# A change to a kernel

A Trainium2 kernel in raw Bass. Each change is traced through the code before it is run; then its result is given, and at the end why.

## The inputs

The reference program's inputs, by name, type and shape:

~~~text
x: float32 [8, 512, 256]
condB_zX: float32 [8]
condB_zY: float32 [8]
condB_zR: float32 [8]
itok_B_0_2: int32 [8]
L0_ffn_router_weight: float32 [256, 8]
L0_ffn_gate_up_proj: float32 [8, 256, 512]
L0_ffn_gate_up_proj_bias: float32 [8, 512]
L0_ffn_down_proj: float32 [8, 256, 256]
L0_ffn_down_proj_bias: float32 [8, 256]
L1_cond_W1: float32 [256, 64]
L1_cond_b1: float32 [64]
L1_cond_v: float32 [64]
L1_ffn_kernel: bfloat16 [256, 256]
L1_ffn_input_scale: float32 [1]
L1_ffn_kernel_scale: float32 [1]
L1_ffn_bias: bfloat16 [256]
~~~

## The kernel

This version passes the check below. Parts that the changes do not touch are left out, as marked.

~~~python
from contextlib import ExitStack
import concourse.bass as bass
from concourse import mybir
ALU = mybir.AluOpType
ACT = mybir.ActivationFunctionType
AX = mybir.AxisListType
F32 = mybir.dt.float32
F32R = mybir.dt.float32r
BF16 = mybir.dt.bfloat16
I32 = mybir.dt.int32
U32 = mybir.dt.uint32
P = 128
ALPHA, LIMIT = 1.702, 7.0
NEG = -1.0e30
EXPONENT_BITS = 0x7F800000
FP8_LEAST_NORMAL = 2.0 ** -6
FP8_GRID = 1.5 * 2.0 ** 20
ROW_BIG = 1.0e6
def later(n, s, k, unroll, count):
    if isinstance(n, int) and n == count - 1:
        return None
    return n + 1, (s + 1) % unroll, k + (1 if s == unroll - 1 else 0)
def steps_peeled(eng, count, unroll, step):
    last = count // unroll - 1
    for n in range(2 * unroll):
        step(n, n % unroll, n // unroll)
    with eng.Fori(2, last) as k:
        for s in range(unroll):
            step(k * unroll + s, s, k)
    for s in range(unroll):
        step(last * unroll + s, s, last)
    return last
def ds(i, n=1):
    return bass.ds(i, n)
def wait_count(eng, semaphore, count):
    if not isinstance(count, int) or count > 0:
        eng.wait_ge(semaphore, count)
def wait_alone(eng, semaphore, count, passed, passed_count):
    eng.wait_ge(passed, passed_count)
    eng.wait_ge(semaphore, count)
def steps(eng, count, unroll, step):
    for n in range(2 * unroll):
        step(n, n % unroll, n // unroll)
    with eng.Fori(2, count // unroll) as k:
        for s in range(unroll):
            step(k * unroll + s, s, k)
def earlier(n, s, k, back, unroll):
    if isinstance(n, int) and n < back:
        return None
    return n - back, (s - back) % unroll, k - (1 if s < back else 0)
def adaln_ffn_kernel(nc, x, zx, zy, zr, kinds, router_w, gate_up_w, gate_up_b, down_w, down_b,
                     w1, b1, v, ffn_k, in_scale, k_scale, ffn_b, out):
    B, S, H = x.shape
    E = router_w.shape[1]
    I = down_w.shape[1]
    A = w1.shape[1]
    F = ffn_k.shape[1]
    GU = 2 * I
    TB = S // P
    NT = B * TB
    KH, KI = H // P, I // P
    assert B == E and H == I == F == 256 and TB == 4 and B % 2 == 0
    UNROLL = 4
    MOST = (2 * B * S - E) // P + E
    NB = -(-MOST // UNROLL) * UNROLL
    T = B * S
    GT = 8
    MW = 2 * S - P
    x_v = x.rearrange("b (t p) h -> b p t h", p=P)
    out_v = out.rearrange("b (t p) h -> b p t h", p=P)
    gate_up_v = gate_up_w.rearrange("e (k p) f -> e p k f", p=P)
    down_v = down_w.rearrange("e (k p) h -> e p k h", p=P)
    u_rows = nc.dram_tensor("u_rows", [T, H], F32).ap()
    y_rows = nc.dram_tensor("y_rows", [2 * T, H], F32).ap()
    u_v = u_rows.rearrange("(b t p) h -> b p t h", p=P, t=TB)
    y_v = y_rows.rearrange("(c b t p) h -> c b p t h", p=P, t=TB, b=B)
    score_rows = nc.dram_tensor("score_rows", [B, S], F32).ap()
    max_rows = nc.dram_tensor("max_rows", [B, S], F32).ap()
    with ExitStack() as ctx:
        def sem(name):
            return ctx.enter_context(nc.semaphore(name))
        def memory(scope):
            return lambda name, shape, dt=F32: scope.enter_context(nc.sbuf_tensor(name, shape, dt))
        bank = [ctx.enter_context(nc.psum_tensor(f"bank{i}", [P, 512], F32)) for i in range(8)]
        sb = memory(ctx)
        X = sb("X", [P, NT, H + 1])
        tok_w = sb("tok_w", [P, 2, NT])
        ident = sb("ident", [P, P])
        with ExitStack() as ab:
# ... lines 90 to 92 left out
            dn_hi = sb("dn_hi", [P, E, KI, H], F32R)
            dn_lo = sb("dn_lo", [P, E, KI, H], F32R)
            gu_bias = sb("gu_bias", [2, 2, E, I], F32R)
            dn_bias = sb("dn_bias", [2, E, H], F32R)
            ones2 = sb("ones2", [2, P], F32R)
# ... lines 98 to 100 left out
            with ExitStack() as a:
                sb = memory(a)
                x_hi = sb("x_hi", [P, 2, TB, H], F32R)
                x_lo = sb("x_lo", [P, 2, TB, H], F32R)
                flow = sb("flow", [P, 2, TB, H])
                pair = sb("pair", [P, TB, H])
                uT = sb("uT", [P, KH, S])
                raw_gu = sb("raw_gu", [P, KH, GU])
                raw_dn = sb("raw_dn", [P, KI, H])
                raw_gb = sb("raw_gb", [P, E * GU // P])
                raw_db = sb("raw_db", [P, E * H // P])
                flat_gb = sb("flat_gb", [P, 2, E * GU // P], F32R)
                flat_db = sb("flat_db", [P, 2, E * H // P], F32R)
                diff_f = uT[:].rearrange("p k s -> p (k s)")[:, 0:5 * P].rearrange("p (m c) -> p m c", c=P)
                diff = sb("diff", [P, 5, P], F32R)
                above = sb("above", [P, P], BF16)
                ones_b = sb("ones_b", [P, P], BF16)
                zs = sb("zs", [P, 5, B])
                router_sb = sb("router_sb", [P, KH, E])
                logits = sb("logits", [P, TB, E])
                best = sb("best", [P, TB, 8])
                best_i = sb("best_i", [P, TB, 8], U32)
                top = sb("top", [P, NT, 2])
                top_i = sb("top_i", [P, NT, 2])
                expert_f = sb("expert_f", [P, E])
                pick = sb("pick", [P, 2, E, NT])
                picked = sb("picked", [P, E, NT], BF16)
                follow = sb("follow", [P, E, NT])
                totals = sb("totals", [P, E, NT])
                upto = sb("upto", [P, E, NT])
                ends = sb("ends", [P, 6, E])
                ends_i = sb("ends_i", [P, 2, E], I32)
                slot_i = sb("slot_i", [P, 3, 2, NT], I32)
                slot_q = sb("slot_q", [P, 2, NT])
                slot_b = sb("slot_b", [P, 2, NT])
                column_i = sb("column_i", [P, P], I32)
# ... lines 137 to 139 left out
                is_b_of = flow_row[:, 0:2 * GT * NB].bitcast(BF16).rearrange(
                    "p (d g v n) -> p d g v n", d=2, g=GT, v=2)
                is_b = flow_row[:, 2 * GT * NB:3 * GT * NB].bitcast(BF16).rearrange(
                    "p (d g n) -> p d g n", d=2, g=GT)
                tile_no = sb("tile_no", [P, 2 * NT], BF16)
                row_one = sb("row_one", [P, 1])
                pair_no = sb("pair_no", [P, 4, NB])
                row_i = sb("row_i", [P, 1], I32)
                row_f = sb("row_f", [P, 1])
                slot_f = sb("slot_f", [P, 2, NT])
                odds = sb("odds", [P, 3, NT])
                blk_i = sb("blk_i", [1, NB], I32)
                blk_f = sb("blk_f", [1, NB])
# ... lines 153 to 167 left out
        sb = memory(ctx)
# ... lines 169 to 208 left out
        pool_const = sem("pool_const")
        diff_step = sem("diff_step")
        z_loaded = sem("z_loaded")
        router_loaded = sem("router_loaded")
        z_step = sem("z_step")
        x_loaded = [sem(f"x_loaded{i}") for i in range(2)]
        w_loaded = sem("w_loaded")
        matrix_ready = sem("matrix_ready")
        x_hi_ready = sem("x_hi_ready")
        x_lo_ready = sem("x_lo_ready")
        flow_ready = sem("flow_ready")
        lap_ready = sem("lap_ready")
        pair_ready = sem("pair_ready")
# ... lines 222 to 226 left out
        logits_psum = sem("logits_psum")
        logits_ready = sem("logits_ready")
        best_step = sem("best_step")
        index_step = sem("index_step")
        top_ready = sem("top_ready")
        hi_ready = sem("hi_ready")
        raw_used = sem("raw_used")
        bias_loaded = sem("bias_loaded")
        bias_step = sem("bias_step")
        bias_placed = sem("bias_placed")
        route_step = sem("route_step")
        picked_ready = sem("picked_ready")
        ranks_ready = sem("ranks_ready")
# ... lines 240 to 300 left out
        ZX, ZY, ZR, ZRN, SLOPE = range(5)
# ... lines 302 to 304 left out
        rank_bank = bank[7][:, 0:E * NT].rearrange("p (e t) -> p e t", t=NT)
        total_bank = bank[1][:, 0:E * NT].rearrange("p (e t) -> p e t", t=NT)
        turn_bank = bank[0][:, 0:2 * NB].rearrange("p (v n) -> p v n", v=2)
        W_DMAS, BIAS_DMAS, PLACE_DMAS = 2, 2, 6
        MIDDLE, FIRST, LAST, BEFORE, AFTER = range(5)
        N_CONST_A = 9
        DIFF_STEPS = 14
        N_Z = 9
        C_DMAS = 9
        GROUPS = 2 * NT // GT
        block = ctx.enter_context(nc.Block())
        @block.sync
        def _(sp):
            for i, z in enumerate((zx, zy, zr)):
                sp.dma_start(zs[:, i, :], z.partition_broadcast(P)).then_inc(z_loaded, 16)
            sp.dma_start(router_sb[:], router_w.rearrange("(k p) e -> p k e", p=P)).then_inc(router_loaded, 16)
            sp.dma_start(raw_gb[:], gate_up_b.rearrange("e (a f) -> (e a) f", a=P // E)).then_inc(bias_loaded, 16)
            sp.dma_start(raw_db[:], down_b.rearrange("e (a f) -> (e a) f", a=P // E)).then_inc(bias_loaded, 16)
            def load(n, s, k):
                sp.dma_start(X[:, ds(n * TB, TB), 0:H],
                             x_v[ds(n)].rearrange("b p t h -> (b p) t h")).then_inc(x_loaded[s], 16)
                wait_count(sp, raw_used, 2 * n)
                sp.dma_start(raw_gu[:], gate_up_v[ds(n)].rearrange("e p k f -> (e p) k f")).then_inc(w_loaded, 16)
                sp.dma_start(raw_dn[:], down_v[ds(n)].rearrange("e p k h -> (e p) k h")).then_inc(w_loaded, 16)
            steps(sp, B, 2, load)
            sp.wait_ge(bias_step, 5)
            for half in range(2):
                for two in range(2):
                    part = E * GU // P // 2
                    sp.dma_start(gu_bias[half:half + 1, two].bitcast(F32).rearrange("r e i -> r (e i)"),
# ... lines 335 to 338 left out
            for s in range(UNROLL):
                sp.wait_ge(outs_stored[s], 16 * (NB // UNROLL))
            for dst, src in ((w1_sb[:], w1.rearrange("(k p) a -> p k a", p=P)),
                             (b1_sb[:], b1.rearrange("(a o) -> a o", o=1)),
# ... lines 343 to 348 left out
                             (bias_f[:], ffn_b.partition_broadcast(P))):
                sp.dma_start(dst, src).then_inc(c_loaded, 16)
            def load_y(n, s, k):
                wait_count(sp, mixed, n - 1)
                for c in range(2):
                    sp.dma_start(picks[:, s, c], y_v[c, ds(n)].rearrange("b p t h -> (b p) t h")).then_inc(y_loaded[s], 16)
                if (last := earlier(n, s, k, 1, 2)) is not None:
                    keep(*last)
            def keep(n, s, k):
                sp.wait_ge(xT_psum, 2 * n + 2)
                sp.dma_start(X[:, ds(n * TB, TB), 0:H], mix[:, s]).then_inc(mixed_kept[s], 16)
                sp.wait_ge(row_ready, n + 1)
                sp.dma_start(score_rows[ds(n), :], score_row[0:1, s, :]).then_inc(row_stored[s], 16)
            steps(sp, B, 2, load_y)
            keep(B - 1, 1, 0)
            for s in range(2):
                sp.wait_ge(row_stored[s], 16 * (B // 2))
            sp.dma_start(scores[:], score_rows).then_inc(scores_loaded, 16)
            sp.wait_ge(max_ready, 1)
            sp.dma_start(max_rows, row_max[:]).then_inc(max_stored, 16)
            sp.wait_ge(max_stored, 16)
            def spread_max(n, s, k):
                wait_count(sp, expo_ready, TB * (n - 1))
                sp.dma_start(neg_max[:, s, :],
                             max_rows[ds(n), :].rearrange("b s -> (b s)").partition_broadcast(P)).then_inc(max_loaded[s], 16)
            steps(sp, B, 2, spread_max)
        @block.gpsimd
        def _(pool):
            pool.memset(ident[:], 0.0).then_inc(pool_const, 1)
            pool.memset(diff_f, 0.0).then_inc(diff_step, 1)
            pool.memset(ones_b[:], 1.0).then_inc(pool_const, 1)
            pool.iota(column_i[:], [[1, P]], base=0, channel_multiplier=0).then_inc(pool_const, 1)
            pool.iota(slot_i[:, 2], [[NT, 2], [1, NT]], base=0, channel_multiplier=0).then_inc(pool_const, 1)
            pool.iota(row_i[:], [[0, 1]], base=0, channel_multiplier=1).then_inc(pool_const, 1)
            pool.iota(blk_i[:], [[P, NB]], base=0, channel_multiplier=0).then_inc(pool_const, 1)
# ... lines 384 to 402 left out
            def step_a(n, s, k):
                xn = X[:, ds(n * TB, TB), :]
                pool.wait_ge(x_hi_ready, n + 1)
                pool.tensor_tensor(x_lo[:, s], xn[:, :, 0:H], x_hi[:, s].bitcast(F32),
                                   ALU.subtract).then_inc(x_lo_ready, 1)
                wait_count(pool, flow_step, 2 * n)
                pool.tensor_tensor(pair[:, :, 1:H - 1], xn[:, :, 0:H - 2], xn[:, :, 2:H],
                                   ALU.add).then_inc(pair_ready, 1)
                pool.tensor_tensor(pair[:, :, 0:H:H - 1], xn[:, :, 1:H - 1:H - 3], xn[:, :, 1:H - 1:H - 3],
                                   ALU.add).then_inc(pair_ready, 1)
                pool.wait_ge(hi_ready, 2 * n + 2)
                pool.tensor_tensor(dn_lo[:, ds(n)].rearrange("p e k h -> p (e k) h"), raw_dn[:],
                                   dn_hi[:, ds(n)].bitcast(F32).rearrange("p e k h -> p (e k) h"),
                                   ALU.subtract).then_inc(raw_used, 1)
            steps(pool, B, 2, step_a)
            for g in range(GROUPS):
                pool.wait_ge(is_b_ready, 2 * g + 1)
                wait_count(pool, turned, g - 1)
                pool.tensor_tensor(is_b_of[:, g % 2, :, 1, :], is_b[:, g % 2],
                                   tile_no[:, g * GT:(g + 1) * GT].unsqueeze(2).broadcast_to([P, GT, NB]),
                                   ALU.mult).then_inc(is_b_tile, 1)
            pool.wait_ge(slots_ready, 2)
            for s in range(2):
                pool.wait_ge(u_kept[s], 16 * (B // 2))
            AHEAD = 2 * UNROLL
# ... lines 428 to 454 left out
            def step_c(n, s, k):
                if (last := earlier(n, s, k, 1, 2)) is not None:
                    add_bias(*last)
                pool.wait_ge(grid_ready, n + 1)
                pool.tensor_tensor(scaled[:], scaled[:], grid[:], ALU.add).then_inc(lifted, 1)
                pool.wait_ge(lifted, n + 1)
                wait_count(pool, quantT_psum, n)
                pool.tensor_tensor(quant[:], scaled[:], grid[:], ALU.subtract).then_inc(quant_ready, 1)
            def add_bias(n, s, k):
                pool.wait_ge(ffn_ready, 2 * n + 2)
                wait_count(pool, result_ready, n)
                pool.tensor_tensor(ffn_sum[:], ffn[:], bias_f[:].unsqueeze(1).broadcast_to([P, TB, F]),
                                   ALU.add).then_inc(ffn_sum_ready, 1)
# ... lines 468 to 470 left out
        def _(a):
            def step_a(n, s, k):
                a.wait_ge(x_loaded[s], 16 * (k + 1))
                wait_count(a, lap_ready, 2 * (n - 1))
                xn = X[:, ds(n * TB, TB), 0:H]
                a.activation(x_hi[:, s], xn, ACT.Copy).then_inc(x_hi_ready, 1)
                if not (isinstance(n, int) and n < 2):
                    a.wait_ge(u_kept[s], 16 * k)
                    a.wait_ge(uT_psum, 2 * n - 2)
                a.activation(flow[:, s], xn, ACT.Identity, scale=zs[:, ZRN, ds(n)],
                             bias=zs[:, SLOPE, ds(n)]).then_inc(flow_ready, 1)
                a.wait_ge(w_loaded, 16 * W_DMAS * (n + 1))
                a.activation(gu_hi[:, ds(n)].rearrange("p e k (two i) -> p (e k) two i", two=2),
                             raw_gu[:].rearrange("p k (i two) -> p k two i", two=2), ACT.Copy).then_inc(hi_ready, 1)
                a.activation(dn_hi[:, ds(n)].rearrange("p e k h -> p (e k) h"), raw_dn[:],
                             ACT.Copy).then_inc(hi_ready, 1)
                if (last := earlier(n, s, k, 1, 2)) is not None:
                    transposed(*last)
            def transposed(n, s, k):
                a.wait_ge(u_ready, n + 1)
                a.dma_start(u_v[ds(n)].rearrange("b p t h -> (b p) t h"), flow[:, s]).then_inc(u_kept[s], 16)
                wait_count(a, logits_psum, n)
                for half in range(KH):
                    a.wait_ge(uT_psum, 2 * n + half + 1)
                    a.activation(uT[:, half], uT_bank[half][:], ACT.Copy).then_inc(uT_ready, 1)
            a.wait_ge(z_step, 2)
            steps(a, B, 2, step_a)
            transposed(B - 1, 1, 0)
# ... lines 499 to 501 left out
            def rows_rounded(n, s, k):
                d = s % 2
                a.wait_ge(rowT_psum, n + 1)
                a.activation(rowT_hi[:, d], bank[2 + d][:, 0:KH * P].rearrange("p (k n) -> p k n", k=KH),
                             ACT.Copy).then_inc(rowT_hi_ready, 1)
            def step_b(n, s, k):
                if (last := earlier(n, s, k, 2, UNROLL)) is not None:
                    transposed_act(*last)
                if (after := later(n, s, k, UNROLL, NB)) is not None:
                    rows_rounded(*after)
                if (last := earlier(n, s, k, 3, UNROLL)) is not None:
                    finish_down(*last)
                activate(n, s, k)
            def activate(n, s, k):
                a.wait_ge(gate_ready, n + 1)
                a.activation(tanh[:, s % 2], gate[:, s % 2], ACT.Tanh, scale=ALPHA).then_inc(tanh_ready, 1)
            def transposed_act(n, s, k):
                a.wait_ge(actT_psum, n + 1)
                a.activation(actT_hi[:, s % 2],
                             bank[4 + s % 2][:, 0:KI * P].rearrange("p (k n) -> p k n", k=KI),
                             ACT.Copy).then_inc(actT_hi_ready, 1)
            def finish_down(n, s, k):
                a.wait_ge(down_psum, n + 1)
                if not (isinstance(n, int) and n < UNROLL):
                    a.wait_ge(outs_stored[s], 16 * k)
                a.activation(outs[:, s, :], bank[6 + s % 2][:, 0:H], ACT.Copy).then_inc(outs_ready, 1)
            rows_rounded(0, 0, 0)
            K = steps_peeled(a, NB, UNROLL, step_b)
# ... lines 530 to 535 left out
            def scores_of(n, s, k):
                for half in range(KH):
                    a.wait_ge(xT_psum, 2 * n + half + 1)
                    wait_count(a, hidden_psum, n)
                    a.activation(xT[:, half], bank[half][:], ACT.Copy).then_inc(xT_ready, 1)
                a.wait_ge(hidden_psum, n + 1)
                wait_count(a, score_psum, n)
                a.activation(hidden[:], bank[2][0:A, :], ACT.Tanh, bias=b1_sb[:, 0:1]).then_inc(hidden_ready, 1)
            steps(a, B, 2, scores_of)
            def pool_of(n, s, k):
                for l in range(TB):
                    a.wait_ge(expo_ready, TB * n + l + 1)
                    wait_count(a, pool_psum, TB * (n - 1))
                    a.activation(probs[:, s, l], expo[:, l % 2], ACT.Exp,
                                 bias=score_col[:, l, ds(n)]).then_inc(probs_ready, 1)
                if (last := earlier(n, s, k, 1, 2)) is not None:
                    finish(*last)
                if (last := earlier(n, s, k, 2, 2)) is not None:
                    store(*last)
            def finish(n, s, k):
                a.wait_ge(quantT_psum, n + 1)
                wait_count(a, ffn_psum, 2 * n)
                a.activation(quantT[:], bank[4][:].bitcast(BF16).rearrange("p (k n) -> p k n", k=KH),
                             ACT.Copy).then_inc(quantT_ready, 1)
                wait_count(a, ffn_sum_ready, n)
                for g in range(2):
                    a.wait_ge(ffn_psum, 2 * n + g + 1)
                    a.activation(ffn[:, 2 * g:2 * g + 2, :], bank[5 + g][:].rearrange("p (t f) -> p t f", f=F),
                                 ACT.Copy, scale=scales[:, 2:3]).then_inc(ffn_ready, 1)
            def store(n, s, k):
                a.wait_ge(result_ready, n + 1)
                a.dma_start(out_v[ds(n)].rearrange("b p t h -> (b p) t h"), result[:, s]).then_inc(result_stored[s], 16)
# ... lines 568 to 574 left out
        def _(pe):
# ... lines 576 to 594 left out
            def u_transposed(n, s, k):
                pe.wait_ge(u_ready, n + 1)
                wait_count(pe, uT_ready, 2 * n)
                for half in range(KH):
                    for t in range(TB):
                        mm = pe.transpose(uT_bank[half][:, t * P:(t + 1) * P],
                                          flow[:, s, t, half * P:(half + 1) * P], ident[:])
                    mm.then_inc(uT_psum, 1)
            def route(n, s, k):
                wait_count(pe, logits_ready, n)
                pe.wait_ge(uT_ready, 2 * n + 2)
                for t in range(TB):
                    for half in range(KH):
                        mm = pe.matmul(logit_bank[:, t, :], uT[:, half, t * P:(t + 1) * P], router_sb[:, half, :],
                                       start=(half == 0), stop=(half == KH - 1))
                mm.then_inc(logits_psum, 1)
            pe.wait_ge(pool_const, N_CONST_A)
            pe.wait_ge(matrix_ready, 1)
            pe.wait_ge(router_loaded, 16)
            steps(pe, B, 2, step_a)
            route(B - 2, 0, 0)
            u_transposed(B - 1, 1, 0)
            route(B - 1, 1, 0)
            pe.wait_ge(picked_ready, 1)
            pe.matmul(rank_bank, above[:], picked[:], start=True, stop=True)
            pe.matmul(total_bank, ones_b[:], picked[:], start=True, stop=True).then_inc(ranks_ready, 1)
            for g in range(GROUPS):
                pe.wait_ge(is_q_ready, g + 1)
                pe.wait_ge(is_b_ready, 2 * g + 2)
                pe.wait_ge(is_b_tile, g + 1)
                for j in range(GT):
                    mm = pe.matmul(turn_bank, is_q[:, g % 2, j, :], is_b_of[:, g % 2, j],
                                   start=(g == 0 and j == 0), stop=(g == GROUPS - 1 and j == GT - 1))
                mm.then_inc(turned, 1)
            def rows_transposed(n, s, k):
                pe.wait_ge(rows_loaded[s], 16 * (k + 1))
                for half in range(KH):
                    mm = pe.transpose(bank[2 + s % 2][:, half * P:(half + 1) * P],
                                      rows[:, s, half * P:(half + 1) * P], ident[:])
                mm.then_inc(rowT_psum, 1)
            def split_product(acc, hi, lo, w_hi, w_lo, bias, expert, parts):
                pe.matmul(acc, ones2[:], bias, start=True, stop=False)
                for part in range(parts):
                    for left, right in ((hi, w_hi), (lo, w_hi), (hi, w_lo)):
                        mm = pe.matmul(acc, left[:, part, :],
                                       right[:, ds(expert), part, :].rearrange("p e f -> p (e f)"),
                                       start=False, stop=(part == parts - 1 and right is w_lo))
                return mm
            def gate_up(n, s, k, expert):
                d = s % 2
                pe.wait_ge(rowT_lo_ready, n + 1)
                split_product(bank[d][:], rowT_hi[:, d], rowT_lo[:, d], gu_hi, gu_lo,
                              gu_bias[:, :, ds(expert), :].rearrange("r two e i -> r two (e i)"), expert, KH).then_inc(gu_psum, 1)
            def act_transposed(n, s, k):
                d = s % 2
                pe.wait_ge(act_ready, n + 1)
                for half in range(KI):
                    mm = pe.transpose(bank[4 + d][:, half * P:(half + 1) * P],
                                      act[:, d, half * P:(half + 1) * P], ident[:])
                mm.then_inc(actT_psum, 1)
            def down(n, s, k, expert):
                d = s % 2
                pe.wait_ge(actT_lo_ready, n + 1)
                split_product(bank[6 + d][:, 0:H], actT_hi[:, d], actT_lo[:, d], dn_hi, dn_lo,
                              dn_bias[:, ds(expert), :].rearrange("r e h -> r (e h)"), expert, KI).then_inc(down_psum, 1)
            def expert_of(n):
                return pe.value_load(block_expert[0:1, ds(n)], min_val=0, max_val=E - 1)
            def step_b(n, s, k):
                expert = expert_of(n)
                if (last := earlier(n, s, k, 3, UNROLL)) is not None:
                    down(*last, expert_of(last[0]))
                if (last := earlier(n, s, k, 2, UNROLL)) is not None:
                    act_transposed(*last)
                if (after := later(n, s, k, UNROLL, NB)) is not None:
                    rows_transposed(*after)
                gate_up(n, s, k, expert)
# ... lines 671 to 674 left out
            K = steps_peeled(pe, NB, UNROLL, step_b)
# ... lines 676 to 705 left out
            def pool_of(n, s, k):
                pe.wait_ge(probs_ready, TB * (n + 1))
                for j in range(TB):
                    wait_count(pe, pooled_ready, TB * (n - 1) + j + 1)
                    for l in range(TB):
                        mm = pe.matmul(bank[j][:, 0:H + 1], probs[:, s, l, j * P:(j + 1) * P],
                                       X[:, ds(n * TB + l), :].rearrange("p t h -> p (t h)"),
                                       start=(l == 0), stop=(l == TB - 1))
                    mm.then_inc(pool_psum, 1)
                if (last := earlier(n, s, k, 1, 2)) is not None:
                    finish(*last)
# ... lines 717 to 743 left out
        def _(dve):
            dve.wait_ge(z_loaded, 48)
            dve.tensor_scalar(zs[:, ZRN, :], zs[:, ZR, :], -1.0, None, ALU.mult).then_inc(z_step, 1)
            dve.scalar_tensor_tensor(out=zs[:, SLOPE, :], in0=zs[:, ZX, :], scalar=-2.0, in1=zs[:, ZR, :],
                                     op0=ALU.mult, op1=ALU.add).then_inc(z_step, 1)
            dve.wait_ge(pool_const, 6)
            dve.tensor_copy(row_f[:], row_i[:]).then_inc(z_step, 1)
            dve.tensor_copy(expert_f[:], column_i[:, 0:E]).then_inc(z_step, 1)
            dve.tensor_copy(blk_f[:], blk_i[:]).then_inc(z_step, 1)
            dve.wait_ge(z_step, 5)
            dve.tensor_scalar(row_one[:], row_f[:], 1.0, None, ALU.add).then_inc(z_step, 1)
            dve.tensor_copy(column[:], column_i[:]).then_inc(z_step, 1)
            dve.tensor_copy(tile_no[:], slot_i[:, 2].rearrange("p c t -> p (c t)")).then_inc(z_step, 1)
            dve.memset(follow[:], 1.0).then_inc(z_step, 1)
            dve.wait_ge(z_step, N_Z)
            dve.memset(follow[:, :, 0:1], 0.0).then_inc(z_step, 1)
            dve.memset(ones2[:].bitcast(F32), 1.0).then_inc(z_step, 1)
            dve.wait_ge(z_step, N_Z + 2)
            dve.wait_ge(diff_step, DIFF_STEPS)
            dve.tensor_copy(diff[:], diff_f).then_inc(matrix_ready, 1)
            dve.wait_ge(pool_const, N_CONST_A)
            dve.wait_ge(bias_loaded, 16 * BIAS_DMAS)
            dve.tensor_scalar(raw_gb[:, 1:E * GU // P:2], raw_gb[:, 1:E * GU // P:2], 1.0, None,
                              ALU.add).then_inc(bias_step, 1)
# ... lines 768 to 772 left out
            dve.tensor_tensor(flat_db[:, 1, :], raw_db[:], flat_db[:, 0, :].bitcast(F32),
                              ALU.subtract).then_inc(bias_step, 1)
            dve.wait_ge(bias_step, 4)
            dve.tensor_tensor(flat(1), mixed_gb, flat(0).bitcast(F32), ALU.subtract).then_inc(bias_step, 1)
            def step_a(n, s, k):
                u = flow[:, s]
                dve.wait_ge(flow_ready, n + 1)
                dve.tensor_tensor(u, u, X[:, ds(n * TB, TB), 0:H], ALU.mult).then_inc(flow_step, 1)
                dve.wait_ge(pair_ready, 2 * n + 2)
                dve.wait_ge(flow_step, 2 * n + 1)
# ... lines 783 to 787 left out
                    ug = u[:, 2 * g:2 * g + 2, :]
                    op = dve.scalar_tensor_tensor(out=ug, in0=lap[s][g][:].rearrange("p (t h) -> p t h", h=H),
                                                  scalar=zs[:, ZY, ds(n)], in1=ug, op0=ALU.mult, op1=ALU.add)
                op.then_inc(u_ready, 1)
                dve.wait_ge(hi_ready, 2 * n + 2)
                dve.tensor_tensor(gu_lo[:, ds(n)].rearrange("p e k (two i) -> p (e k) two i", two=2),
                                  raw_gu[:].rearrange("p k (i two) -> p k two i", two=2),
                                  gu_hi[:, ds(n)].bitcast(F32).rearrange("p e k (two i) -> p (e k) two i", two=2),
                                  ALU.subtract).then_inc(raw_used, 1)
                if (last := earlier(n, s, k, 2, 2)) is not None:
                    best_two(*last)
            def best_two(n, s, k):
                dve.wait_ge(logits_psum, n + 1)
                dve.tensor_copy(logits[:], logit_bank).then_inc(logits_ready, 1)
                wait_alone(dve, logits_ready, n + 1, z_step, N_Z)
                for t in range(TB):
                    op = dve.max(best[:, t], logits[:, t])
                op.then_inc(best_step, 1)
                wait_alone(dve, best_step, n + 1, z_step, N_Z)
                for t in range(TB):
                    op = dve.max_index(best_i[:, t], best[:, t], logits[:, t])
                op.then_inc(index_step, 1)
                dve.wait_ge(index_step, n + 1)
                dve.tensor_copy(top[:, ds(n * TB, TB), :], best[:, :, 0:2]).then_inc(top_ready, 1)
                dve.tensor_copy(top_i[:, ds(n * TB, TB), :], best_i[:, :, 0:2]).then_inc(top_ready, 1)
            K = steps_peeled(dve, B, 2, step_a)
            best_two(B - 2, 0, K)
            best_two(B - 1, 1, K)
            done = [0]
            def then(instruction):
                done[0] += 1
                instruction.then_inc(route_step, 1)
                dve.wait_ge(route_step, done[0])
            dve.wait_ge(top_ready, 2 * B)
            dve.tensor_tensor(odds[:, 0], top[:, :, 1], top[:, :, 0], ALU.subtract).then_inc(gap_ready, 1)
            for c in range(2):
                op = dve.tensor_tensor(pick[:, c], expert_f[:].unsqueeze(2).broadcast_to([P, E, NT]),
                                       top_i[:, :, c].unsqueeze(1).broadcast_to([P, E, NT]), ALU.is_equal)
            then(op)
            dve.tensor_tensor(picked[:], pick[:, 0], pick[:, 1], ALU.add).then_inc(picked_ready, 1)
            dve.wait_ge(ranks_ready, 1)
            then(dve.tensor_copy(totals[:], total_bank))
            flat = lambda m: m[:].rearrange("p e t -> p (e t)")
            then(dve.tensor_tensor_scan(flat(upto), flat(follow), flat(totals), 0.0, ALU.mult, ALU.add))
            COUNT, PADDED, END, FILLED, ONE = range(5)
            ends_of = lambda i: ends[:, i, :]
            dve.tensor_copy(ends_of(COUNT), upto[:, :, NT - 1])
            then(dve.memset(ends_of(ONE), 1.0))
            then(dve.tensor_scalar(ends_i[:, 0, :], ends_of(COUNT), float(P - 1), None, ALU.add))
            then(dve.tensor_scalar(ends_i[:, 1, :], ends_i[:, 0, :], 7, 7, ALU.logical_shift_right,
                                   ALU.logical_shift_left))
            then(dve.tensor_copy(ends_of(PADDED), ends_i[:, 1, :]))
            then(dve.tensor_tensor_scan(ends_of(END), ends_of(ONE), ends_of(PADDED), 0.0, ALU.mult, ALU.add))
            then(dve.tensor_tensor(ends_of(PADDED), ends_of(END), ends_of(PADDED), ALU.subtract))
            then(dve.tensor_tensor(ends_of(FILLED), ends_of(PADDED), ends_of(COUNT), ALU.add))
            then(dve.tensor_tensor(upto[:], upto[:], totals[:], ALU.subtract))
            then(dve.tensor_tensor(upto[:], upto[:], rank_bank, ALU.add))
            then(dve.tensor_tensor(upto[:], upto[:], ends_of(PADDED).unsqueeze(2).broadcast_to([P, E, NT]),
                                   ALU.add))
            for c in range(2):
                op = dve.tensor_tensor(pick[:, c], pick[:, c], upto[:], ALU.mult)
            then(op)
            for c in range(2):
                op = dve.tensor_reduce(slot_f[:, c, :], pick[:, c].rearrange("p e t -> p t e"), AX.X, ALU.add)
            then(op)
            then(dve.tensor_copy(slot_i[:, 0], slot_f[:]))
            dve.tensor_scalar(slot_i[:, 1], slot_i[:, 0], P - 1, None, ALU.bitwise_and)
# ... lines 855 to 860 left out
            for g in range(GROUPS):
# ... lines 862 to 870 left out
                dve.tensor_scalar(is_b_of[:, d, :, 0, :], is_b[:, d], row_one[:, 0:1], None,
                                  ALU.mult).then_inc(is_b_ready, 1)
            then(dve.tensor_tensor(blk_past, blk_f[:].unsqueeze(2).broadcast_to([1, NB, E]),
                                   ends[0:1, END, :].unsqueeze(1).broadcast_to([1, NB, E]), ALU.is_ge))
            then(dve.tensor_reduce(blk_e[:], blk_past, AX.X, ALU.add))
            dve.tensor_scalar(block_expert[:], blk_e[:], float(E - 1), None, ALU.min).then_inc(experts_ready, 1)
            NUMBER, OUTSIDE, SECOND, ROW = range(4)
# ... lines 878 to 887 left out
            then(dve.scalar_tensor_tensor(out=pair_no[:, ROW], in0=pair_no[:, NUMBER], scalar=-1.0,
                                          in1=pair_no[:, SECOND], op0=ALU.add, op1=ALU.add))
            dve.tensor_scalar(slot_src[:], pair_no[:, ROW], 0.0, None, ALU.max).then_inc(slots_ready, 1)
            dve.wait_ge(odds_ready, 1)
            then(dve.tensor_scalar(odds[:, 2], odds[:, 1], 1.0, None, ALU.add))
            then(dve.reciprocal(tok_w[:, 0, :], odds[:, 2]))
            then(dve.tensor_tensor(tok_w[:, 1, :], odds[:, 1], tok_w[:, 0, :], ALU.mult))
            def rows_low(n, s, k):
                d = s % 2
                dve.wait_ge(rowT_hi_ready, n + 1)
                dve.tensor_tensor(rowT_lo[:, d], bank[2 + d][:, 0:KH * P].rearrange("p (k n) -> p k n", k=KH),
                                  rowT_hi[:, d].bitcast(F32), ALU.subtract).then_inc(rowT_lo_ready, 1)
            def step_b(n, s, k):
                if (last := earlier(n, s, k, 2, UNROLL)) is not None:
                    act_low(*last)
                if (after := later(n, s, k, UNROLL, NB)) is not None:
                    rows_low(*after)
                if (last := earlier(n, s, k, 1, UNROLL)) is not None:
                    activated(*last)
                clip(n, s, k)
            def clip(n, s, k):
                d = s % 2
                dve.wait_ge(gu_psum, n + 1)
                dve.tensor_scalar(gate[:, d], bank[d][:, 0:I], LIMIT, 0.5, ALU.min,
                                  ALU.mult).then_inc(gate_ready, 1)
                dve.tensor_scalar(up[:, d], bank[d][:, I:GU], LIMIT + 1.0, 1.0 - LIMIT, ALU.min,
                                  ALU.max).then_inc(up_ready, 1)
                dve.wait_ge(up_ready, n + 1)
                dve.tensor_tensor(glu[:, d], gate[:, d], up[:, d], ALU.mult).then_inc(glu_ready, 1)
            def activated(n, s, k):
                d = s % 2
                dve.wait_ge(tanh_ready, n + 1)
                dve.wait_ge(glu_ready, n + 1)
                dve.scalar_tensor_tensor(out=act[:, d], in0=tanh[:, d], scalar=1.0, in1=glu[:, d],
                                         op0=ALU.add, op1=ALU.mult).then_inc(act_ready, 1)
            def act_low(n, s, k):
                d = s % 2
                dve.wait_ge(actT_hi_ready, n + 1)
                dve.tensor_tensor(actT_lo[:, d], bank[4 + d][:, 0:KI * P].rearrange("p (k n) -> p k n", k=KI),
                                  actT_hi[:, d].bitcast(F32), ALU.subtract).then_inc(actT_lo_ready, 1)
            rows_low(0, 0, 0)
            K = steps_peeled(dve, NB, UNROLL, step_b)
# ... lines 930 to 933 left out
            def table(instruction):
                tdone[0] += 1
                instruction.then_inc(table_step, 1)
                dve.wait_ge(table_step, tdone[0])
# ... lines 938 to 979 left out
            def copy_scores(n, s, k):
                dve.wait_ge(score_psum, n + 1)
                if not (isinstance(n, int) and n < 2):
                    dve.wait_ge(row_stored[s], 16 * k)
                dve.tensor_copy(score_row[:, s, :], bank[3][0:1, :]).then_inc(row_ready, 1)
                dve.tensor_copy(score_col[:, :, ds(n)].rearrange("p t n -> p (t n)"),
                                bank[4][:, 0:TB]).then_inc(col_ready, 1)
# ... lines 987 to 989 left out
            def stat(instruction):
                mdone[0] += 1
                instruction.then_inc(max_step, 1)
                dve.wait_ge(max_step, mdone[0])
            dve.wait_ge(scores_loaded, 16)
            LOWEST = -3.0e38
# ... lines 996 to 1007 left out
            def exponents(n, s, k):
                kind = dve.value_load(kind_row_i[0:1, 1, ds(n)], min_val=0, max_val=2)
                dve.wait_ge(max_loaded[s], 16 * (k + 1))
                for l in range(TB):
                    lo = S - P - P * l
                    wait_count(dve, probs_ready, TB * n + l - 1)
                    dve.tensor_tensor(expo[:, l % 2], neg_max[:, s, :],
                                      masks[:, ds(kind), lo:lo + S].rearrange("p m s -> p (m s)"),
                                      ALU.add).then_inc(expo_ready, 1)
# ... lines 1017 to 1038 left out
            def add_up(n, s, k):
                dve.wait_ge(ffn_sum_ready, n + 1)
                if not (isinstance(n, int) and n < 2):
                    dve.wait_ge(result_stored[s], 16 * k)
                dve.tensor_tensor(result[:, s], X[:, ds(n * TB, TB), 0:H], ffn_sum[:],
                                  ALU.add).then_inc(result_ready, 1)
# ... lines 1045 to 1047 left out
_INS = ["x", "condB_zX", "condB_zY", "condB_zR", "itok_B_0_2", "L0_ffn_router_weight", "L0_ffn_gate_up_proj",
        "L0_ffn_gate_up_proj_bias", "L0_ffn_down_proj", "L0_ffn_down_proj_bias", "L1_cond_W1", "L1_cond_b1",
        "L1_cond_v", "L1_ffn_kernel", "L1_ffn_input_scale", "L1_ffn_kernel_scale", "L1_ffn_bias"]
def kernel(**inputs):
# ... lines 1052 to 1056 left out
    for name in _INS:
        a = np.ascontiguousarray(inputs[name])
        arrays[f"in_{name}"] = a
        args.append(nc.dram_tensor(f"in_{name}", a.shape, mybir.dt.from_np(a.dtype), kind="ExternalInput").ap())
    args.append(nc.dram_tensor("out_0", inputs["x"].shape, F32, kind="ExternalOutput").ap())
# ... lines 1062 to 1065 left out
~~~

## The check

Each version is built for the chip and then run in the instruction-level simulator with its race detector on. The run must end, and the outputs must be finite and agree with the reference within bounds. A version can fail by a data race, a semaphore race, a deadlock, NaN or inf, wrong values, a read of memory that it has not written, or a refusal by the build. The simulator fills memory that was never written with NaN and refuses most reads of bytes that still belong to an earlier tile. The race detector takes semaphore waits and drains, with what follows from them, as order. Queue order serves between TensorE's matmuls and transposes, except in the row-tile case below; on another engine it does not order a compute instruction's write after an earlier compute instruction's read, whatever the distance. It also counts as data races, when nothing orders them, two engines on one PSUM bank and 32-partition quadrant, reads included; two matmuls from different row tiles of one tiling mode into one bank and quadrant; and two Pool instructions in which different Q7 cores both read or both write the same 16 partitions, the cores being counted from each operand's start partition. A wait on an engine's compute instruction covers its earlier compute instructions. Most reads of SBUF or PSUM bytes last written under another tensor's name are refused, padding included.

## Change 1, to the kernel above

~~~diff
--- before.py
+++ after.py
@@ -105,8 +105,8 @@
                 flow = sb("flow", [P, 2, TB, H])
                 pair = sb("pair", [P, TB, H])
                 uT = sb("uT", [P, KH, S])
-                raw_gu = sb("raw_gu", [P, KH, GU])
-                raw_dn = sb("raw_dn", [P, KI, H])
+                raw_gu = sb("raw_gu", [P, 2, KH, GU])
+                raw_dn = sb("raw_dn", [P, 2, KI, H])
                 raw_gb = sb("raw_gb", [P, E * GU // P])
                 raw_db = sb("raw_db", [P, E * H // P])
                 flat_gb = sb("flat_gb", [P, 2, E * GU // P], F32R)
@@ -123,11 +123,12 @@
                 top = sb("top", [P, NT, 2])
                 top_i = sb("top_i", [P, NT, 2])
                 expert_f = sb("expert_f", [P, E])
-                pick = sb("pick", [P, 2, E, NT])
-                picked = sb("picked", [P, E, NT], BF16)
-                follow = sb("follow", [P, E, NT])
-                totals = sb("totals", [P, E, NT])
-                upto = sb("upto", [P, E, NT])
+                raw_row, NE = raw_gu[:].rearrange("p s k f -> p (s k f)"), E * NT
+                part = lambda i, n: raw_row[:, i * NE:(i + n) * NE]
+                pick = part(0, 2).rearrange("p (c e t) -> p c e t", c=2, e=E)
+                follow, totals, upto = (part(i, 1).rearrange("p (e t) -> p e t", e=E) for i in (2, 3, 4))
+                picked = part(5, 1).bitcast(BF16)[:, 0:NE].rearrange("p (e t) -> p e t", e=E)
+                pair_no = raw_row[:, 6 * NE:6 * NE + 4 * NB].rearrange("p (v n) -> p v n", v=4)
                 ends = sb("ends", [P, 6, E])
                 ends_i = sb("ends_i", [P, 2, E], I32)
                 slot_i = sb("slot_i", [P, 3, 2, NT], I32)
@@ -143,7 +144,6 @@
                     "p (d g n) -> p d g n", d=2, g=GT)
                 tile_no = sb("tile_no", [P, 2 * NT], BF16)
                 row_one = sb("row_one", [P, 1])
-                pair_no = sb("pair_no", [P, 4, NB])
                 row_i = sb("row_i", [P, 1], I32)
                 row_f = sb("row_f", [P, 1])
                 slot_f = sb("slot_f", [P, 2, NT])
@@ -212,7 +212,7 @@
         router_loaded = sem("router_loaded")
         z_step = sem("z_step")
         x_loaded = [sem(f"x_loaded{i}") for i in range(2)]
-        w_loaded = sem("w_loaded")
+        w_loaded = [sem(f"w_loaded{i}") for i in range(2)]
         matrix_ready = sem("matrix_ready")
         x_hi_ready = sem("x_hi_ready")
         x_lo_ready = sem("x_lo_ready")
@@ -323,9 +323,9 @@
             def load(n, s, k):
                 sp.dma_start(X[:, ds(n * TB, TB), 0:H],
                              x_v[ds(n)].rearrange("b p t h -> (b p) t h")).then_inc(x_loaded[s], 16)
-                wait_count(sp, raw_used, 2 * n)
-                sp.dma_start(raw_gu[:], gate_up_v[ds(n)].rearrange("e p k f -> (e p) k f")).then_inc(w_loaded, 16)
-                sp.dma_start(raw_dn[:], down_v[ds(n)].rearrange("e p k h -> (e p) k h")).then_inc(w_loaded, 16)
+                wait_count(sp, raw_used, 2 * (n - 1))
+                sp.dma_start(raw_gu[:, s], gate_up_v[ds(n)].rearrange("e p k f -> (e p) k f")).then_inc(w_loaded[s], 16)
+                sp.dma_start(raw_dn[:, s], down_v[ds(n)].rearrange("e p k h -> (e p) k h")).then_inc(w_loaded[s], 16)
             steps(sp, B, 2, load)
             sp.wait_ge(bias_step, 5)
             for half in range(2):
@@ -411,7 +411,7 @@
                 pool.tensor_tensor(pair[:, :, 0:H:H - 1], xn[:, :, 1:H - 1:H - 3], xn[:, :, 1:H - 1:H - 3],
                                    ALU.add).then_inc(pair_ready, 1)
                 pool.wait_ge(hi_ready, 2 * n + 2)
-                pool.tensor_tensor(dn_lo[:, ds(n)].rearrange("p e k h -> p (e k) h"), raw_dn[:],
+                pool.tensor_tensor(dn_lo[:, ds(n)].rearrange("p e k h -> p (e k) h"), raw_dn[:, s],
                                    dn_hi[:, ds(n)].bitcast(F32).rearrange("p e k h -> p (e k) h"),
                                    ALU.subtract).then_inc(raw_used, 1)
             steps(pool, B, 2, step_a)
@@ -479,10 +479,10 @@
                     a.wait_ge(uT_psum, 2 * n - 2)
                 a.activation(flow[:, s], xn, ACT.Identity, scale=zs[:, ZRN, ds(n)],
                              bias=zs[:, SLOPE, ds(n)]).then_inc(flow_ready, 1)
-                a.wait_ge(w_loaded, 16 * W_DMAS * (n + 1))
+                a.wait_ge(w_loaded[s], 16 * W_DMAS * (k + 1))
                 a.activation(gu_hi[:, ds(n)].rearrange("p e k (two i) -> p (e k) two i", two=2),
-                             raw_gu[:].rearrange("p k (i two) -> p k two i", two=2), ACT.Copy).then_inc(hi_ready, 1)
-                a.activation(dn_hi[:, ds(n)].rearrange("p e k h -> p (e k) h"), raw_dn[:],
+                             raw_gu[:, s].rearrange("p k (i two) -> p k two i", two=2), ACT.Copy).then_inc(hi_ready, 1)
+                a.activation(dn_hi[:, ds(n)].rearrange("p e k h -> p (e k) h"), raw_dn[:, s],
                              ACT.Copy).then_inc(hi_ready, 1)
                 if (last := earlier(n, s, k, 1, 2)) is not None:
                     transposed(*last)
@@ -616,8 +616,8 @@
             u_transposed(B - 1, 1, 0)
             route(B - 1, 1, 0)
             pe.wait_ge(picked_ready, 1)
-            pe.matmul(rank_bank, above[:], picked[:], start=True, stop=True)
-            pe.matmul(total_bank, ones_b[:], picked[:], start=True, stop=True).then_inc(ranks_ready, 1)
+            pe.matmul(rank_bank, above[:], picked, start=True, stop=True)
+            pe.matmul(total_bank, ones_b[:], picked, start=True, stop=True).then_inc(ranks_ready, 1)
             for g in range(GROUPS):
                 pe.wait_ge(is_q_ready, g + 1)
                 pe.wait_ge(is_b_ready, 2 * g + 2)
@@ -754,11 +754,8 @@
             dve.tensor_scalar(row_one[:], row_f[:], 1.0, None, ALU.add).then_inc(z_step, 1)
             dve.tensor_copy(column[:], column_i[:]).then_inc(z_step, 1)
             dve.tensor_copy(tile_no[:], slot_i[:, 2].rearrange("p c t -> p (c t)")).then_inc(z_step, 1)
-            dve.memset(follow[:], 1.0).then_inc(z_step, 1)
+            dve.memset(ones2[:].bitcast(F32), 1.0).then_inc(z_step, 1)
             dve.wait_ge(z_step, N_Z)
-            dve.memset(follow[:, :, 0:1], 0.0).then_inc(z_step, 1)
-            dve.memset(ones2[:].bitcast(F32), 1.0).then_inc(z_step, 1)
-            dve.wait_ge(z_step, N_Z + 2)
             dve.wait_ge(diff_step, DIFF_STEPS)
             dve.tensor_copy(diff[:], diff_f).then_inc(matrix_ready, 1)
             dve.wait_ge(pool_const, N_CONST_A)
@@ -791,7 +788,7 @@
                 op.then_inc(u_ready, 1)
                 dve.wait_ge(hi_ready, 2 * n + 2)
                 dve.tensor_tensor(gu_lo[:, ds(n)].rearrange("p e k (two i) -> p (e k) two i", two=2),
-                                  raw_gu[:].rearrange("p k (i two) -> p k two i", two=2),
+                                  raw_gu[:, s].rearrange("p k (i two) -> p k two i", two=2),
                                   gu_hi[:, ds(n)].bitcast(F32).rearrange("p e k (two i) -> p (e k) two i", two=2),
                                   ALU.subtract).then_inc(raw_used, 1)
                 if (last := earlier(n, s, k, 2, 2)) is not None:
@@ -819,14 +816,17 @@
                 instruction.then_inc(route_step, 1)
                 dve.wait_ge(route_step, done[0])
             dve.wait_ge(top_ready, 2 * B)
+            dve.wait_ge(raw_used, 2 * B)
+            dve.memset(follow[:, :, 0:1], 0.0)
+            dve.memset(follow[:, :, 1:NT], 1.0)
             dve.tensor_tensor(odds[:, 0], top[:, :, 1], top[:, :, 0], ALU.subtract).then_inc(gap_ready, 1)
             for c in range(2):
                 op = dve.tensor_tensor(pick[:, c], expert_f[:].unsqueeze(2).broadcast_to([P, E, NT]),
                                        top_i[:, :, c].unsqueeze(1).broadcast_to([P, E, NT]), ALU.is_equal)
             then(op)
-            dve.tensor_tensor(picked[:], pick[:, 0], pick[:, 1], ALU.add).then_inc(picked_ready, 1)
+            dve.tensor_tensor(picked, pick[:, 0], pick[:, 1], ALU.add).then_inc(picked_ready, 1)
             dve.wait_ge(ranks_ready, 1)
-            then(dve.tensor_copy(totals[:], total_bank))
+            then(dve.tensor_copy(totals, total_bank))
             flat = lambda m: m[:].rearrange("p e t -> p (e t)")
             then(dve.tensor_tensor_scan(flat(upto), flat(follow), flat(totals), 0.0, ALU.mult, ALU.add))
             COUNT, PADDED, END, FILLED, ONE = range(5)
@@ -840,12 +840,12 @@
             then(dve.tensor_tensor_scan(ends_of(END), ends_of(ONE), ends_of(PADDED), 0.0, ALU.mult, ALU.add))
             then(dve.tensor_tensor(ends_of(PADDED), ends_of(END), ends_of(PADDED), ALU.subtract))
             then(dve.tensor_tensor(ends_of(FILLED), ends_of(PADDED), ends_of(COUNT), ALU.add))
-            then(dve.tensor_tensor(upto[:], upto[:], totals[:], ALU.subtract))
-            then(dve.tensor_tensor(upto[:], upto[:], rank_bank, ALU.add))
-            then(dve.tensor_tensor(upto[:], upto[:], ends_of(PADDED).unsqueeze(2).broadcast_to([P, E, NT]),
+            then(dve.tensor_tensor(upto, upto, totals, ALU.subtract))
+            then(dve.tensor_tensor(upto, upto, rank_bank, ALU.add))
+            then(dve.tensor_tensor(upto, upto, ends_of(PADDED).unsqueeze(2).broadcast_to([P, E, NT]),
                                    ALU.add))
             for c in range(2):
-                op = dve.tensor_tensor(pick[:, c], pick[:, c], upto[:], ALU.mult)
+                op = dve.tensor_tensor(pick[:, c], pick[:, c], upto, ALU.mult)
             then(op)
             for c in range(2):
                 op = dve.tensor_reduce(slot_f[:, c, :], pick[:, c].rearrange("p e t -> p t e"), AX.X, ALU.add)
~~~

### Trace

1. The diff, in order.
 - `raw_gu` and `raw_dn` gain a slot axis of 2.
 - `pick`, `follow`, `totals`, `upto`, `picked` and `pair_no` become views of `raw_gu`.
 - `w_loaded` becomes a list of two semaphores.
 - SP `load`: the wait on `raw_used` goes from `2 * n` to `2 * (n - 1)`, and both weight DMAs write slot `s`.
 - Pool, ACT and DVE read slot `s`; ACT waits `w_loaded[s]` for `16 * W_DMAS * (k + 1)`.
 - PE reads `picked` as a view.
 - DVE drops both early `follow` memsets and the wait for `N_Z + 2`; the `ones2` memset moves ahead of the `N_Z` wait.
 - DVE gains `dve.wait_ge(raw_used, 2 * B)` and two memsets of `follow` before routing; `[:]` disappears from several views.

2. Space. `raw_gu` grows by 2*512 floats (4096 bytes) and `raw_dn` by 2*256 floats (2048 bytes), 6144 in all. The constants point to E = 8: B == E, P // E is used as a count, and E * NT must fit a 512-float bank. Then NT = 32, NE = 256, MOST = 8184 // 128 + 8 = 71 and NB = 72. The removed tensors held 2048 + 512 + 3 * 1024 + 1152 = 6784 bytes, so the total shrinks. The views need 6 * 256 + 4 * 72 = 1824 floats of 2048, so they fit and do not overlap each other.

3. Z counts. The increments of `z_step` before the wait are 2, then 3, then `row_one`, `column`, `tile_no` and `ones2`: 9, which equals `N_Z`. The later `wait_alone(..., z_step, N_Z)` remains met. `ones2` is written under its own name before `matrix_ready`, on which PE waits, so its readers are covered.

4. The views. Are the weight bytes still being read when `follow` is written? Each step gives `raw_used` one increment from Pool and one from DVE, 2 * B in total, so the wait for 2 * B needs all of them. ACT's reads precede these through `hi_ready`. `follow[:, :, 0:1]` and `follow[:, :, 1:NT]` are disjoint and together cover the tensor. The next `then(op)` waits on a later DVE instruction, which covers both memsets before the scan. `picked` is fully written before `picked_ready`; its bf16 moving operand has unit step and lies in SBUF. `totals` and `upto` are each written before being read. This part holds.

5. The weight semaphores. Slot 0 receives loads 0, 2, 4, ... with two DMAs each, and ACT waits 32, 64, ... . A DMA of load n + 2 into the same slot is issued after `raw_used >= 2 * (n + 1)`. Pool has at most n + 2 increments and DVE at most n + 2 without load n + 2, so at least n from each are in, but that alone does not show that step n is read by both.

6. Is slot 0 free when load 2 is issued? SP waits `raw_used >= 2`. The intended pair is Pool step 0 and DVE step 0. Could Pool steps 0 and 1 supply it?
 - Pool step 1 waits `x_hi_ready` 2, `flow_step` 2 and `hi_ready` 4.
 - On DVE, `gu_lo` comes after the flow work, after the `lap` product that increments `u_ready`, and after `hi_ready`. The line that brings `flow_step` to 2 is among the omitted ones between the `flow_step` wait and that product, so it precedes `gu_lo` of step 0.
 - ACT step 1 waits `x_loaded[1]` and `w_loaded[1]`; its `lap_ready` count is 0, and its `transposed(0)` comes after both `hi_ready` increments. Load 1 waits for nothing, because its count is 0.
 On these lines nothing orders Pool's second increment after DVE's first. The count 2 can be met by Pool alone while `gu_lo` of step 0 has not read `raw_gu[:, 0]`. The wait can thus be met by different increments, and behind it the DMA could overwrite bytes DVE still needs.
 In the earlier version load n waited for 2 * n, and Pool could not reach step n without load n, so only n plus n was possible. The looser count removes that property.

7. The reverse lead: DVE step 1 waits `pair_ready` 4, a Pool instruction after Pool's `dn_lo` of step 0, and that covers it. Only Pool can lead.

8. The moved wait also throttled the `X` loads, so the first trips of SP need replaying.
 - Load 0: `X` tile 0 with `x_loaded[0]` += 16; count -2, no wait; weights to slot 0.
 - Load 1: `X` tile 1 with `x_loaded[1]` += 16; count 0, no wait; weights to slot 1.
 - Load 2: the `X` DMA is issued before this step's wait, and raises `x_loaded[0]` again.
 Nothing on SP waits between the `X` DMA of load 0 and that of load 2. Previously load 1 waited `raw_used >= 2`, which implied that ACT had passed `x_loaded[0] >= 16`.

9. Does another line hold the `X` DMA of load 2 back until ACT passes `a.wait_ge(x_loaded[0], 16)`? The other SP lines before it are DMA issues only. The DMAs of one issuing engine do not complete in FIFO order. The Trainium skill's page DMA: Bandwidth & Descriptors states that a DMA's 16 increments come from engines finishing independently, and that two DMAs in flight on one semaphore can satisfy a wait for the first before it has landed. Here the wait for 16 may be met by a mix of increments from tiles 0 and 2.

10. Middle trip n = 4: its `X` DMA follows only load 3's wait for `raw_used >= 4`. Pool and DVE at two each means steps 0 and 1, so tile 2 need not have been waited for, and tiles 2 and 4 share `x_loaded[0]`. The last pair, 5 and 7, is the same on `x_loaded[1]`. Every trip from 2 on has the fault.

11. Weighing. The space, the new views, the `z_step` count and the added 2 * B wait hold. Two faults remain. The shared `x_loaded[0]` comes first, needs no particular lead between engines, and concerns ACT's first wait on that semaphore. The ambiguous `raw_used >= 2` wait follows, and its consequence would be a data race on `raw_gu[:, 0]`. Both are first of all waits that different increments can meet, so a semaphore race is the forecast, with a data race as the nearer alternative.

Verdict before the run: it fails with a semaphore race (chance of passing: 3 in 100).

### Result

The version failed with a semaphore race.

~~~text
SemaphoreRace: Activation (I-1166) waits for semaphore $105 x_loaded0 >= 16, which can be met by SP (I-58) (incremented it to 16) and also by SP (I-64) (incremented it to 32): on hardware the wait may pass after either.
~~~

## Trying a fix

Steps 8 and 9 found this: I-58 and I-64 are likely the `X` DMAs of loads 0 and 2, both raising `x_loaded0`. The `raw_used` wait must precede the `X` DMA; for step 6, Pool must wait for DVE's previous `gu_lo`, making that count exact.

~~~diff
--- before.py
+++ after.py
@@ -322,7 +322,7 @@
             sp.dma_start(raw_db[:], down_b.rearrange("e (a f) -> (e a) f", a=P // E)).then_inc(bias_loaded, 16)
             def load(n, s, k):
+                wait_count(sp, raw_used, 2 * (n - 1))
                 sp.dma_start(X[:, ds(n * TB, TB), 0:H],
                              x_v[ds(n)].rearrange("b p t h -> (b p) t h")).then_inc(x_loaded[s], 16)
-                wait_count(sp, raw_used, 2 * (n - 1))
                 sp.dma_start(raw_gu[:, s], gate_up_v[ds(n)].rearrange("e p k f -> (e p) k f")).then_inc(w_loaded[s], 16)
                 sp.dma_start(raw_dn[:, s], down_v[ds(n)].rearrange("e p k h -> (e p) k h")).then_inc(w_loaded[s], 16)
@@ -412,4 +412,5 @@
                                    ALU.add).then_inc(pair_ready, 1)
                 pool.wait_ge(hi_ready, 2 * n + 2)
+                wait_count(pool, raw_used, 2 * n)
                 pool.tensor_tensor(dn_lo[:, ds(n)].rearrange("p e k h -> p (e k) h"), raw_dn[:, s],
                                    dn_hi[:, ds(n)].bitcast(F32).rearrange("p e k h -> p (e k) h"),
~~~

Pool increment n + 1 now follows DVE increment n, while `pair_ready` already orders the reverse lead. Thus 2 * (n - 1) means both engines finished step n - 2, so ACT has passed that tile's `x_loaded[s]` and `w_loaded[s]` waits before load n. The new Pool wait needs only DVE step n - 1, whose visible inputs do not need the waiting `dn_lo`, so no cycle shows. Left-out lines remain the risk; a pass is likely. Chance of passing: 84 in 100.

The patched version passed the check.

The run confirms that the two hunks together pass the simulator's check; the patched version was not run on a chip. The patch cures the fault. The `raw_gu` slots stay doubled, but from load 2 on each `X` DMA now waits for Pool and DVE, where by the printed lines `x_hi_ready` at `n - 1` would do, and Pool loses part of its lead over DVE. Two semaphores, one per engine, could replace the Pool wait. Neither hunk was run alone.

## Why change 1 failed

The settled rule for a wait for at least a count is that an increment it did not count is safe when it is ordered after the wait, or after the increments that the wait counted. The second `X` DMA on the semaphore was ordered after neither. Before the change, load 1's wait for `2 * n` = 2 needed Pool and DVE step 0, and both follow ACT's `hi_ready` and so its first wait on that semaphore.

A chip could be harmed too. The Trainium skill's page DMA: Bandwidth & Descriptors states that completions of a later DMA on a shared semaphore can fill the count before the earlier one has landed, with stale partitions observed on trn2. ACT, which copies tile 0 to `x_hi`, could then read stale data; not run for this kernel.

The trace in hindsight. The forecast was right. Steps 8 and 9 decided it, and they hold. Step 2 took E = 8 as a guess ("the constants point to"). Step 6 placed the second `flow_step` increment in left-out lines. Its second fault, a `raw_used` count of 2 that Pool alone could supply, was not reported, and no run shows it alone. The patched version does not have it: `wait_count(pool, raw_used, 2 * n)` keeps Pool from giving its next increment before DVE's previous one. The failing result did not by itself confirm step 4's finding that the views hold; the patched version keeps them and passes in the simulator.

To carry over. When double-buffering loosens a producer's wait, list every DMA issued behind that wait, including those for other buffers, and check that, of two DMAs on one semaphore of which the consumer's wait counts only the earlier, the later is still ordered after that wait, or after the increments which it counts.
